# A change to a kernel

A Trainium2 kernel in Tile for eight cores. Each change is traced through the code before it is run; then its result is given, and at the end why.

## The inputs

From the reference program:

~~~python
kernel_name = 'mk_sandwich_d2_jaxref_r4_d745db'
~~~

The reference program's inputs, by name, type and shape, before any split over the cores:

~~~text
L0_attn_x: bfloat16 [4, 1024, 256]
L0_attn_wq: bfloat16 [256, 256]
L0_attn_bq: bfloat16 [256]
L0_attn_wk: bfloat16 [256, 256]
L0_attn_bk: bfloat16 [256]
L0_attn_wv: bfloat16 [256, 256]
L0_attn_bv: bfloat16 [256]
L0_attn_wo: bfloat16 [256, 256]
L0_attn_bo: bfloat16 [256]
L0_ffn_sg_w: bfloat16 [512, 256]
L0_ffn_su_w: bfloat16 [512, 256]
L0_ffn_sd_w: bfloat16 [256, 512]
L0_ffn_router_w: bfloat16 [8, 256]
L0_ffn_routing_bias: bfloat16 [8]
L0_ffn_wg: bfloat16 [8, 512, 256]
L0_ffn_wu: bfloat16 [8, 512, 256]
L0_ffn_wd: bfloat16 [8, 256, 512]
L1_attn_Wq: bfloat16 [256, 256]
L1_attn_bq: bfloat16 [256]
L1_attn_Wk: bfloat16 [256, 64]
L1_attn_bk: bfloat16 [64]
L1_attn_Wv: bfloat16 [256, 64]
L1_attn_bv: bfloat16 [64]
L1_attn_Wo: bfloat16 [256, 256]
L1_attn_bo: bfloat16 [256]
L1_ffn_gate_w: bfloat16 [8, 256]
L1_ffn_W1: bfloat16 [8, 384, 256]
L1_ffn_W2: bfloat16 [8, 256, 192]
L1_ffn_Ws1: bfloat16 [768, 256]
L1_ffn_Ws2: bfloat16 [256, 384]
~~~

## The kernel

This version passes the check below.

~~~python
import concourse.bass as bass
import concourse.tile as tile
from concourse import mybir
from concourse.masks import make_identity
BF = mybir.dt.bfloat16
F32 = mybir.dt.float32
FR = mybir.dt.float32r
ALU = mybir.AluOpType
ACT = mybir.ActivationFunctionType
AX = mybir.AxisListType
RG = [list(range(8))]
SHIFT = 160.0
def input_shard_spec():
    r8 = ("core_a", "core_b", "hbm")
    r4 = ("core_a", "core_b")
    return {
        "L0_attn_x": (None, r8, None),
        "L0_ffn_wg": (r8, None, None),
        "L0_ffn_wu": (r8, None, None),
        "L0_ffn_wd": (r8, None, None),
        "L0_ffn_sg_w": (r4, "hbm"),
        "L0_ffn_su_w": (r4, "hbm"),
        "L0_ffn_sd_w": ("hbm", r4),
        "L1_ffn_W1": (r8, None, None),
        "L1_ffn_W2": (r8, None, None),
    }
def kernel(tc, ins, outs):
    nc = tc.nc
    out = outs[0]
    with tc.sbuf_pool(name="cst", bufs=1) as cst, tc.sbuf_pool(name="wk", bufs=2) as wk, tc.sbuf_pool(
        name="wk3", bufs=3
    ) as wk3, tc.sbuf_pool(name="wk8", bufs=7) as wk8, tc.psum_pool(name="psc", bufs=2) as psc, tc.psum_pool(name="pgen", bufs=2) as pgen, tc.psum_pool(
        name="pacc", bufs=1
    ) as pacc, tc.psum_pool(name="pav", bufs=1) as pav:
        def ct(shape, dt, name):
            return cst.tile(shape, dt, name=name)
        with tc.manual_schedule():
            emit(tc, nc, ins, out, cst, wk, wk3, wk8, psc, pgen, pacc, pav)
def emit(tc, nc, ins, out, cst, wk, wk3, wk8, psc, pgen, pacc, pav):
    def ct(shape, dt, name):
        return cst.tile(shape, dt, name=name)
    kp = "(k p) n -> p k n"
    DMA = nc.sync.dma_start
    x0 = ct([128, 4, 256], BF, "x0")
    wkv = ct([128, 2, 512], BF, "wkv")
    bkvr = ct([1, 512], BF, "bkvr")
    bqr = ct([1, 256], BF, "bqr")
    bor = ct([1, 256], BF, "bor")
    wq0 = ct([128, 2, 256], BF, "wq0")
    wo0 = ct([128, 2, 256], BF, "wo0")
    sgu = ct([128, 3, 128], BF, "sgu")
    wg = ct([128, 4, 256], BF, "wg")
    wu = ct([128, 4, 256], BF, "wu")
    wd = ct([128, 2, 512], BF, "wd")
    row = "(o n) -> o n"
    DMA2 = nc.scalar.dma_start
    DMA(out=x0[:, 0, :], in_=ins["L0_attn_x"][0, :, :])
    DMA2(out=x0[:, 1, :], in_=ins["L0_attn_x"][1, :, :])
    DMA(out=x0[:, 2, :], in_=ins["L0_attn_x"][2, :, :])
    DMA2(out=x0[:, 3, :], in_=ins["L0_attn_x"][3, :, :])
    DMA2(out=wkv[:, :, 0:256], in_=ins["L0_attn_wk"][:, :].rearrange(kp, p=128))
    DMA(out=wkv[:, :, 256:512], in_=ins["L0_attn_wv"][:, :].rearrange(kp, p=128))
    DMA(out=bkvr[:, 0:256], in_=ins["L0_attn_bk"][:].rearrange(row, o=1))
    DMA(out=bkvr[:, 256:512], in_=ins["L0_attn_bv"][:].rearrange(row, o=1))
    DMA(out=wg[:], in_=ins["L0_ffn_wg"][0, :, :].rearrange(kp, p=128))
    DMA(out=wu[:], in_=ins["L0_ffn_wu"][0, :, :].rearrange(kp, p=128))
    DMA(out=wd[:], in_=ins["L0_ffn_wd"][0, :, :].rearrange(kp, p=128))
    DMA(out=sgu[:, 0, :], in_=ins["L0_ffn_sg_w"][:, :])
    DMA(out=sgu[:, 1, :], in_=ins["L0_ffn_su_w"][:, :])
    DMA(out=sgu[:, 2, :], in_=ins["L0_ffn_sd_w"][:, :])
    DMA(out=wq0[:], in_=ins["L0_attn_wq"][:, :].rearrange(kp, p=128))
    DMA(out=bqr[:], in_=ins["L0_attn_bq"][:].rearrange(row, o=1))
    DMA(out=wo0[:], in_=ins["L0_attn_wo"][:, :].rearrange(kp, p=128))
    DMA(out=bor[:], in_=ins["L0_attn_bo"][:].rearrange(row, o=1))
    rw = ct([8, 256], BF, "rw")
    rb = ct([128, 8], BF, "rb")
    gw = ct([8, 256], BF, "gw")
    DMA(out=rw[:], in_=ins["L0_ffn_router_w"][:, :])
    DMA(out=rb[:], in_=ins["L0_ffn_routing_bias"][:].partition_broadcast(128))
    DMA(out=gw[:], in_=ins["L1_ffn_gate_w"][:, :])
    wq1r = ct([128, 2, 256], BF, "wq1r")
    wk1r = ct([128, 2, 64], BF, "wk1r")
    wv1 = ct([128, 2, 64], BF, "wv1")
    wo1 = ct([128, 2, 256], BF, "wo1")
    bo1 = ct([128, 256], BF, "bo1")
    bv1 = ct([128, 64], BF, "bv1")
    brq = ct([4, 4, 32], BF, "brq")
    brk = ct([1, 4, 32], BF, "brk")
    def loads1():
        DMA(out=wq1r[:], in_=ins["L1_attn_Wq"][:, :].rearrange(kp, p=128))
        DMA(out=wk1r[:], in_=ins["L1_attn_Wk"][:, :].rearrange(kp, p=128))
        DMA(out=wv1[:], in_=ins["L1_attn_Wv"][:, :].rearrange(kp, p=128))
        DMA(out=brq[:, :, 0:16], in_=ins["L1_attn_bq"][:].rearrange("(h g d) -> g h d", h=4, g=4))
        DMA(out=brk[0:1, :, 0:16], in_=ins["L1_attn_bk"][:].rearrange("(o h d) -> o h d", o=1, h=4))
        DMA(out=wo1[:], in_=ins["L1_attn_Wo"][:, :].rearrange(kp, p=128))
        DMA(out=bo1[:], in_=ins["L1_attn_bo"][:].partition_broadcast(128))
        DMA(out=bv1[:], in_=ins["L1_attn_bv"][:].partition_broadcast(128))
    nhalf = ct([128, 1], F32, "nhalf")
    nc.gpsimd.memset(nhalf[:], -0.5)
    ident = ct([128, 128], BF, "ident")
    make_identity(nc, ident[:])
    ones = ct([1, 512], BF, "ones")
    nc.vector.memset(ones[:], 1.0)
    identf = ct([128, 128], F32, "identf")
    nc.vector.tensor_copy(identf[:], ident[:])
    mask = ct([128, 8], F32, "mask")
    with nc.allow_low_precision("0/1 mask"):
        nc.vector.reduce_sum(mask[:], ident[:].rearrange("p (h e) -> p h e", e=16), axis=AX.X)
    nc.vector.memset(brq[:], 0.0)
    nc.vector.memset(brk[:], 0.0)
    nc.vector.memset(brq[:, :, 16:17], -SHIFT)
    nc.vector.memset(brk[:, :, 16:17], 1.0)
    loads1()
    wo0f = ct([128, 2, 256], FR, "wo0f")
    wq1 = ct([128, 2, 4, 4, 32], BF, "wq1")
    wk1 = ct([128, 2, 4, 32], BF, "wk1")
    def gen(dt=F32, n=512):
        return pgen.tile([128, n], dt, name="gen")
    def sct():
        return psc.tile([128, 2, 512], F32, name="sc")
    def hop(n):
        for _ in range(n):
            yield
    def transp(dst, src, np_=128):
        nc.tensor.transpose(dst, src, ident[0:np_, 0:np_])
    def copy(act, o, s):
        if act:
            nc.scalar.copy(o, s)
        else:
            nc.vector.tensor_copy(o, s)
    def stats(src):
        st = wk8.tile([128, 6], F32, name="st")
        mv = wk8.tile([128, 2], F32, name="mv")
        ve = wk8.tile([128, 1], F32, name="ve")
        rs = wk8.tile([128, 1], F32, name="rs")
        nc.vector.bn_stats(st[:], src)
        nc.vector.bn_aggr(mv[:], st[:])
        nc.gpsimd.tensor_scalar(ve[:], mv[:, 1:2], 1e-5, 1.0, ALU.add, ALU.mult)
        nc.gpsimd.tensor_tensor(rs[:], ve[:], nhalf[:], ALU.pow)
        return mv, rs
    def ln_tile(dst, src, mv, rs):
        nc.vector.tensor_scalar(dst, src, mv[:, 0:1], rs[:], ALU.subtract, ALU.mult)
    def drain(g):
        for _ in g:
            pass
    def seq(*gs):
        for g in gs:
            yield from g
    def par(main, *sides):
        acc = [0.0] * len(sides)
        live = [True] * len(sides)
        for _ in main:
            for k, (g, rate) in enumerate(sides):
                acc[k] += rate
                while live[k] and acc[k] >= 1:
                    acc[k] -= 1
                    live[k] = next(g, "end") != "end"
            yield
        gs = [g for (g, _), l in zip(sides, live) if l]
        while gs:
            gs = [g for g in gs if next(g, "end") != "end"]
            yield
    warm = gen()
    for k in range(30):
        nc.tensor.matmul(warm[:, 0:128], ident[:], ident[:], start=True, stop=True)
    xT0 = ct([128, 2, 512], BF, "xT0")
    kvc = ct([128, 4, 2, 17], F32, "kvc")
    qT0 = ct([128, 2, 512], FR, "qT0")
    ln0 = [stats(x0[:, b, :]) for b in range(4)]
    def l0_in(b):
        xn = wk3.tile([128, 256], BF, name="xn")
        ln_tile(xn[:], x0[:, b, :], *ln0[b])
        tp = gen(BF, 1024)
        for kk in range(2):
            transp(tp[:, kk * 128 : kk * 128 + 128], xn[:, kk * 128 : kk * 128 + 128])
        copy(
            b % 2,
            xT0[:, :, b * 128 : b * 128 + 128],
            tp[:, 0:256].rearrange("p (k t) -> p k t", k=2),
        )
    def l0_kv(p):
        ps = sct()
        for i in range(2):
            b = 2 * p + i
            for kk in range(2):
                nc.tensor.matmul(
                    ps[:, i, :], xT0[:, kk, b * 128 : b * 128 + 128], wkv[:, kk, :], start=kk == 0, stop=False
                )
            nc.tensor.matmul(ps[:, i, :], ones[:, 0:128], bkvr[:], start=False, stop=True)
        kf = wk.tile([128, 2, 256], BF, name="ct")
        vf = wk.tile([128, 2, 2, 129], BF, name="kve")
        mn = wk.tile([128, 2, 256], F32, name="wb")
        ex = wk.tile([128, 2, 256], F32, name="wb1")
        nc.gpsimd.memset(vf[:, :, :, 128:129], 1.0)
        nc.scalar.activation(mn[:], ps[:, :, 0:256], ACT.Relu, scale=-1.0)
        nc.scalar.activation(ex[:], mn[:], ACT.Exp, scale=-1.0)
        nc.scalar.copy(vf[:, :, :, 0:128], ps[:, :, 256:512].rearrange("p b (j n) -> p b j n", j=2))
        nc.vector.scalar_tensor_tensor(kf[:], ps[:, :, 0:256], 0.0, ex[:], ALU.max, ALU.add)
        return kf, vf
    def l0_state(b, kf, vf):
        ps = gen()
        for j in range(2):
            nc.tensor.matmul(
                ps[:, j * 129 : j * 129 + 129],
                kf[:, b % 2, j * 128 : j * 128 + 128],
                vf[:, b % 2, j, :],
                start=j == 0,
                stop=True,
                skip_group_check=True,
            )
        tm = wk.tile([128, 2, 8, 16], F32, name="tm")
        p3 = ps[:, 0:258].rearrange("p (j n) -> p j n", j=2)
        nc.vector.tensor_tensor(
            tm[:],
            p3[:, :, 0:128].rearrange("p j (h e) -> p j h e", e=16),
            mask[:].unsqueeze(1).unsqueeze(3).to_broadcast([128, 2, 8, 16]),
            ALU.mult,
        )
        nc.vector.reduce_sum(kvc[:, b, :, 0:16], tm[:].rearrange("p j h e -> p j e h"), axis=AX.X)
        nc.vector.tensor_copy(kvc[:, b, :, 16], p3[:, :, 128])
    mym = [ct([128, n], BF, "mym%d" % i) for i, n in enumerate((1152, 768, 1536))]
    evm = [ct([128, 8, n], BF, "evm%d" % i) for i, n in enumerate((1152, 768, 1536))]
    mysh, evsh = mym[0][:, 0:384], evm[0][:, :, 0:384]
    myw = [mym[0][:, 384:1152], mym[1][:], mym[2][:, 0:768], mym[2][:, 768:1536]]
    evw = [evm[0][:, :, 384:1152], evm[1][:], evm[2][:, :, 0:768], evm[2][:, :, 768:1536]]
    myl = ct([128, 1280], BF, "myl")
    def w0_share():
        ps = pacc.tile([128, 1024], BF, name="acc")
        for k, a in enumerate((0, 2, 1)):
            transp(ps[:, k * 128 : k * 128 + 128], sgu[:, a, :])
        nc.scalar.copy(mysh[:, 0:256], ps[:, 0:256])
        nc.scalar.mul(mysh[:, 256:384], ps[:, 256:384], 0.5)
    def w0_expert(i):
        ps = (pav if i % 2 == 0 else pacc).tile([128, 1024], BF, name="av" if i % 2 == 0 else "acc")
        for kk in range(2):
            ks = slice(kk * 128, kk * 128 + 128)
            transp(ps[:, kk * 128 : kk * 128 + 128], wg[:, i, ks])
            transp(ps[:, 256 + kk * 128 : 384 + kk * 128], wu[:, i, ks])
            transp(ps[:, 512 + kk * 128 : 640 + kk * 128], wd[:, kk, i * 128 : i * 128 + 128])
        copy(i % 2 == 0, myw[i], ps[:, 0:768])
    def l0_q(j):
        ps = gen()
        js = slice(j * 128, j * 128 + 128)
        for kk in range(2):
            nc.tensor.matmul(ps[:], wq0[:, kk, js], xT0[:, kk, :], start=kk == 0, stop=False)
        nc.tensor.matmul(ps[:], bqr[:, js], ones[:], start=False, stop=True)
        mq = wk.tile([128, 512], F32, name="wb")
        eq = wk.tile([128, 512], F32, name="wb1")
        nc.scalar.activation(mq[:], ps[:], ACT.Relu, scale=-1.0)
        nc.scalar.activation(eq[:], mq[:], ACT.Exp, scale=-1.0)
        nc.vector.scalar_tensor_tensor(qT0[:, j, :], ps[:], 0.0, eq[:], ALU.max, ALU.add)
    l0_in(0)
    l0_in(1)
    l0_in(2)
    l0_in(3)
    kv0 = l0_kv(0)
    kv1 = l0_kv(1)
    w0_expert(0)
    w0_share()
    l0_state(0, *kv0)
    l0_state(1, *kv0)
    w0_expert(1)
    l0_state(2, *kv1)
    l0_state(3, *kv1)
    w0_expert(2)
    w0_expert(3)
    kva = ct([128, 8, 136], F32, "evl")
    dsts = [kva] + evm
    srcs = [kvc[:].rearrange("p b j e -> p (b j e)")] + [m[:] for m in mym]
    with tc.collective(replica_groups=RG, shared_outs=[e[:] for e in dsts], sems=4) as cc:
        incs = [
            cc.remote_dma_broadcast_einops(d[:], m, remote_sem=cc.sems[k], repeat="R p f -> S p R f")
            for k, (d, m) in enumerate(zip(dsts, srcs))
        ]
        for k, d in enumerate(dsts):
            cc.wait_inc(cc.sems[k], incs[k], acquire=[d[:]])
    def gather(dst, src):
        with tc.collective(replica_groups=RG, shared_outs=[dst[:]], sems=1) as cc:
            (rsem,) = cc.sems
            inc = cc.remote_dma_broadcast_einops(dst[:], src[:], remote_sem=rsem, repeat="R p f -> S p R f")
            cc.wait_inc(rsem, inc, acquire=[dst[:]])
    l0_q(0)
    l0_q(1)
    rwT = ct([128, 2, 8], F32, "rwT")
    gwT = ct([128, 2, 8], F32, "gwT")
    ps = gen(BF, 1024)
    for kk in range(2):
        ks = slice(kk * 128, kk * 128 + 128)
        transp(ps[:, kk * 8 : kk * 8 + 8], rw[:, ks], 8)
        transp(ps[:, 16 + kk * 8 : 24 + kk * 8], gw[:, ks], 8)
    nc.scalar.copy(rwT[:].rearrange("p k e -> p (k e)"), ps[:, 0:16])
    nc.scalar.copy(gwT[:].rearrange("p k e -> p (k e)"), ps[:, 16:32])
    nc.scalar.copy(wo0f[:], wo0[:])
    xr = ct([128, 4, 256], F32, "xr")
    xT = ct([128, 2, 512], BF, "xT")
    def chain(b, src, xin, rT, lg_of, act, lag):
        mv1, rs1 = stats(src)
        yield from hop(lag)
        t = wk.tile([128, 256], F32, name="ct")
        nmr = wk8.tile([128, 1], F32, name="nmr")
        nc.vector.scalar_tensor_tensor(t[:], src, rs1[:], xin, ALU.mult, ALU.add)
        nc.vector.scalar_tensor_tensor(nmr[:], mv1[:, 0:1], -1.0, rs1[:], ALU.mult, ALU.mult)
        mv2, rs2 = stats(t[:])
        nc.gpsimd.tensor_scalar(xr[:, b, :], t[:], 1.0, nmr[:], ALU.mult, ALU.add)
        yield from hop(lag)
        bt = slice(b * 128, b * 128 + 128)
        if rT is None:
            xf = wk.tile([128, 256], BF, name="xfb")
            ln_tile(xf[:], t[:], mv2, rs2)
            yield from hop(lag)
            ps = gen(BF, 1024)
            for kk in range(2):
                transp(ps[:, kk * 128 : kk * 128 + 128], xf[:, kk * 128 : kk * 128 + 128])
            copy(act, xT[:, :, bt], ps[:, 0:256].rearrange("p (k t) -> p k t", k=2))
            yield from hop(lag)
            return
        xf = wk.tile([128, 256], F32, name="xf")
        ln_tile(xf[:], t[:], mv2, rs2)
        yield from hop(lag)
        ps = gen()
        for kk in range(2):
            nc.tensor.transpose(ps[:, kk * 128 : kk * 128 + 128], xf[:, kk * 128 : kk * 128 + 128], identf[:])
        xTf = wk.tile([128, 2, 128], F32, name="tm")
        nc.vector.tensor_copy(xTf[:], ps[:, 0:256].rearrange("p (k t) -> p k t", k=2))
        if act:
            nc.scalar.copy(xT[:, :, bt], ps[:, 0:256].rearrange("p (k t) -> p k t", k=2))
        else:
            nc.gpsimd.tensor_copy(xT[:, :, bt], xTf[:])
        yield from hop(lag)
        ps = gen()
        for kk in range(2):
            nc.tensor.matmul(ps[:, 0:8], xTf[:, kk, :], rT[:, kk, :], start=kk == 0, stop=kk == 1)
        yield from lg_of(b, ps[:, 0:8])
    xw, wbs = {}, {}
    wts0 = [ct([128, 8], BF, "wts%d" % b) for b in range(4)]
    def bcast_w(dst, lhs, act):
        n = len(lhs)
        for q in range(0, n, 4):
            m = min(4, n - q)
            ps = gen()
            for k in range(m):
                nc.tensor.matmul(
                    ps[:, k * 128 : k * 128 + 128], lhs[q + k], ident[:], start=k == 0, stop=True, skip_group_check=True
                )
            copy(act, dst[:, q : q + m, :].rearrange("p e t -> p (e t)"), ps[:, 0 : m * 128])
            yield
    def small(n, dt=F32):
        return wk8.tile([128, 8], dt, name=n)
    def route0(act, lag=1):
        def f(b, lp):
            lg, th, pr, pm, m8 = small("lg"), small("th8"), small("pr"), small("pm"), small("m8")
            sm = wk8.tile([128, 1], F32, name="sm")
            wts = wts0[b]
            nc.vector.tensor_tensor(lg[:], lp, rb[:], ALU.add)
            nc.scalar.activation(th[:], lg[:], ACT.Tanh, scale=0.5)
            nc.vector.max(m8[:], lg[:])
            yield from hop(lag)
            nc.vector.tensor_scalar(pr[:], th[:], 1.0, None, ALU.add)
            nc.vector.scalar_tensor_tensor(pm[:], lg[:], m8[:, 1:2], pr[:], ALU.is_ge, ALU.mult)
            nc.vector.reduce_sum(sm[:], pm[:], axis=AX.X)
            nc.vector.reciprocal(sm[:], sm[:])
            nc.vector.tensor_scalar(wts[:], pm[:], sm[:], 0.5, ALU.mult, ALU.mult)
            yield
        return f
    def scale_x(b, act):
        wb = wk.tile([128, 8, 128], BF, name="wb")
        yield from bcast_w(wb, [wts0[b][:, e : e + 1].to_broadcast([128, 128]) for e in range(8)], act)
        xw[b] = wk.tile([128, 8, 2, 128], BF, name="xw")
        for e in range(8):
            nc.gpsimd.tensor_tensor(
                xw[b][:, e, :, :],
                xT[:, :, b * 128 : b * 128 + 128],
                wb[:, e : e + 1, :].to_broadcast([128, 2, 128]),
                ALU.mult,
            )
            if e % 2:
                yield
    def route1(act, lag):
        def f(b, lp):
            lg, pr, pm, m8, nm = small("lg"), small("pr"), small("pm"), small("m8"), small("th8")
            sm = wk8.tile([128, 1], F32, name="sm")
            wts = small("wts", BF)
            nc.vector.tensor_copy(lg[:], lp)
            nc.vector.max(m8[:], lg[:])
            nc.vector.tensor_scalar(nm[:], lg[:], m8[:, 0:1], None, ALU.subtract)
            nc.scalar.activation(pr[:], nm[:], ACT.Exp)
            yield from hop(lag)
            nc.vector.reduce_sum(sm[:], pr[:], axis=AX.X)
            nc.vector.scalar_tensor_tensor(pm[:], lg[:], m8[:, 1:2], pr[:], ALU.is_ge, ALU.mult)
            nc.vector.reciprocal(sm[:], sm[:])
            nc.vector.tensor_scalar(wts[:], pm[:], sm[:], 0.5, ALU.mult, ALU.mult)
            wr = wk.tile([128, 8, 64], BF, name="wr")
            nc.gpsimd.tensor_copy(wr[:], wts[:].unsqueeze(2).to_broadcast([128, 8, 64]))
            yield from hop(lag)
            lhs = []
            for p in range(4):
                for k in range(2):
                    lhs.append(wts[:, 2 * p + k : 2 * p + k + 1].to_broadcast([128, 128]))
                lhs.append(wr[:, 2 * p : 2 * p + 2, :].rearrange("p a c -> p (a c)"))
            wbs[b] = wk.tile([128, 12, 128], BF, name="wb1")
            yield from bcast_w(wbs[b], lhs, act)
        return f
    def ffn(units, silu, tiles, acc):
        n = len(units)
        hs = {}
        def gu(t):
            gl, ul, sc, _ = units[t]
            w = len(gl) * 128
            ps = tiles(t)
            first = True
            for side, lst in ((0, gl), (1, ul)):
                for s, (l0, l1, r0, r1) in enumerate(lst):
                    o = ps[:, side * w + s * 128 : side * w + s * 128 + 128]
                    nc.tensor.matmul(o, l0, r0, start=first, stop=False, skip_group_check=True)
                    nc.tensor.matmul(o, l1, r1, start=False, stop=True, skip_group_check=True)
                    first = False
            aa = wk3.tile([128, 256], BF, name="aa")
            hh = wk8.tile([128, 256], BF, name="hh")
            if silu:
                nc.scalar.activation(aa[:, 0:w], ps[:, 0:w], ACT.Silu)
            else:
                th = wk3.tile([128, 256], BF, name="th")
                nc.scalar.activation(th[:, 0:w], ps[:, 0:w], ACT.Tanh, scale=0.5)
                nc.vector.scalar_tensor_tensor(aa[:, 0:w], th[:, 0:w], 1.0, ps[:, 0:w], ALU.add, ALU.mult)
            if silu:
                nc.vector.scalar_tensor_tensor(hh[:, 0:w], aa[:, 0:w], 2.0, ps[:, w : 2 * w], ALU.mult, ALU.mult)
            else:
                nc.vector.tensor_tensor(hh[:, 0:w], aa[:, 0:w], ps[:, w : 2 * w], ALU.mult)
            if sc is not None:
                nc.gpsimd.tensor_tensor(hh[:, 0:w], hh[:, 0:w], sc, ALU.mult)
            hs[t] = hh
        def down(t):
            ds = units[t][3]
            hh = hs.pop(t)
            for s, d in enumerate(ds):
                nc.tensor.matmul(
                    acc[:],
                    hh[:, s * 128 : s * 128 + 128],
                    d,
                    start=(t == 0 and s == 0),
                    stop=(t == n - 1 and s == len(ds) - 1),
                    skip_group_check=True,
                )
        done = 0
        for t in range(n):
            gu(t)
            if t >= min(5, n - 2):
                for _ in range(2):
                    if done < t - 1:
                        down(done)
                        done += 1
            yield
        while done < n:
            down(done)
            done += 1
            yield
    def gen_tiles(t):
        return gen()
    def mix_tiles(t):
        return sct()[:, 0, :] if t % 2 else gen()
    accs = {}
    def ffn0(b, silu, tiles):
        bt = slice(b * 128, b * 128 + 128)
        x0r = (xT[:, 0, bt], xT[:, 1, bt])
        units = []
        for ip in range(2):
            g, u, d = [], [], []
            for i in (2 * ip, 2 * ip + 1):
                g.append((evsh[:, 2 * i, 0:128], evsh[:, 2 * i + 1, 0:128]) + x0r)
                u.append((evsh[:, 2 * i, 256:384], evsh[:, 2 * i + 1, 256:384]) + x0r)
                d.append(evsh[:, 2 * i : 2 * i + 2, 128:256])
            units.append((g, u, None, d))
        for ip in range(2):
            for e in range(8):
                xe = (xw[b][:, e, 0, :], xw[b][:, e, 1, :])
                g, u, d = [], [], []
                for i in (2 * ip, 2 * ip + 1):
                    W = evw[i]
                    g.append((W[:, e, 0:128], W[:, e, 128:256]) + x0r)
                    u.append((W[:, e, 256:384], W[:, e, 384:512]) + xe)
                    d.append(W[:, e, 512:768])
                units.append((g, u, None, d))
        accs[b] = pacc.tile([128, 256], F32, name="acc")
        yield from ffn(units, silu, tiles, accs[b])
    KV = ct([128, 8, 136], FR, "KV")
    def l0_out(b, act, lag):
        kvs = wk8.tile([128, 2, 17], F32, name="kvs")
        nc.vector.reduce_sum(
            kvs[:].rearrange("p j e -> p (j e)"),
            kva[:, :, b * 34 : b * 34 + 34].rearrange("p r f -> p f r"),
            axis=AX.X,
        )
        for j in range(2):
            nc.vector.tensor_tensor(
                KV[:, 2 * b + j, 0:128].rearrange("p (h e) -> p h e", e=16),
                mask[:].unsqueeze(2).to_broadcast([128, 8, 16]),
                kvs[:, j, 0:16].unsqueeze(1).to_broadcast([128, 8, 16]),
                ALU.mult,
            )
        nc.vector.tensor_tensor(
            KV[:, 2 * b : 2 * b + 2, 128:136],
            mask[:].unsqueeze(1).to_broadcast([128, 2, 8]),
            kvs[:, :, 16].unsqueeze(2).to_broadcast([128, 2, 8]),
            ALU.mult,
        )
        yield from hop(lag)
        ps = gen()
        for j in range(2):
            nc.tensor.matmul(
                ps[:, j * 136 : j * 136 + 136],
                qT0[:, j, b * 128 : b * 128 + 128],
                KV[:, b * 2 + j, :],
                start=j == 0,
                stop=True,
                skip_group_check=True,
            )
        zz = wk8.tile([128, 2, 8], F32, name="zz")
        z = wk8.tile([128, 2, 8], F32, name="z")
        pv = ps[:, 0:272].rearrange("p (j f) -> p j f", j=2)
        nc.vector.tensor_scalar(zz[:], pv[:, :, 128:136], 1e-6, None, ALU.add)
        nc.vector.reciprocal(z[:], zz[:])
        att = wk.tile([128, 256], F32, name="mn")
        nc.vector.tensor_tensor(
            att[:].rearrange("p (j h e) -> p j h e", j=2, e=16),
            pv[:, :, 0:128].rearrange("p j (h e) -> p j h e", e=16),
            z[:].unsqueeze(3).to_broadcast([128, 2, 8, 16]),
            ALU.mult,
        )
        yield from hop(lag)
        tp = gen()
        for j in range(2):
            nc.tensor.transpose(tp[:, j * 128 : j * 128 + 128], att[:, j * 128 : j * 128 + 128], identf[:])
        aT = wk.tile([128, 256], FR, name="ex")
        copy(act, aT[:], tp[:, 0:256])
        yield from hop(lag)
        ps = sct()[:, 0, :]
        for j in range(2):
            nc.tensor.matmul(ps[:, 0:256], aT[:, j * 128 : j * 128 + 128], wo0f[:, j, :], start=j == 0, stop=False)
        nc.tensor.matmul(ps[:, 0:256], ones[:, 0:128], bor[:], start=False, stop=True)
        yield
        yield from chain(b, ps[:, 0:256], x0[:, b, :], rwT, route0(act, lag), act, lag)
    bq1T = ct([128, 4], F32, "bq1T")
    bk1T = ct([128, 1], F32, "bk1T")
    s4 = ct([128, 4, 256], F32, "s4")
    kve, q1 = {}, {}
    def att_setup():
        nc.gpsimd.memset(wq1[:], 0.0)
        nc.gpsimd.memset(wk1[:], 0.0)
        for kk in range(2):
            nc.gpsimd.tensor_copy(
                wq1[:, kk, :, :, 0:16], wq1r[:, kk, :].rearrange("p (h g d) -> p g h d", h=4, g=4)
            )
            nc.gpsimd.tensor_copy(wk1[:, kk, :, 0:16], wk1r[:, kk, :].rearrange("p (h d) -> p h d", h=4))
        ps = gen(BF, 1024)
        transp(ps[:, 0:4], brq[:].rearrange("g h d -> g (h d)"), 4)
        transp(ps[:, 4:5], brk[:].rearrange("g h d -> g (h d)"), 1)
        nc.vector.tensor_copy(bq1T[:], ps[:, 0:4])
        nc.vector.tensor_copy(bk1T[:], ps[:, 4:5])
        yield
    def att_pre(b, lag):
        bt = slice(b * 128, b * 128 + 128)
        kvm = wk.tile([128, 196], BF, name="kvm")
        kve[b] = wk.tile([128, 8, 196], BF, name="kve")
        q1[b] = wk.tile([128, 4, 128], BF, name="q1")
        nc.gpsimd.memset(kvm[:, 128:196], 1.0)
        ps = gen()
        for kk in range(2):
            nc.tensor.matmul(
                ps[:, 0:128], wk1[:, kk, :, :].rearrange("p h d -> p (h d)"), xT[:, kk, bt], start=kk == 0, stop=kk == 1, skip_group_check=True
            )
        for kk in range(2):
            nc.tensor.matmul(ps[:, 128:192], xT[:, kk, bt], wv1[:, kk, :], start=False, stop=kk == 1, skip_group_check=True)
        nc.vector.tensor_scalar(kvm[:, 0:128], ps[:, 0:128], bk1T[:, 0:1], None, ALU.add)
        nc.vector.tensor_tensor(
            kvm[:, 128:196].rearrange("p (h e) -> p h e", e=17)[:, :, 0:16],
            ps[:, 128:192].rearrange("p (h d) -> p h d", d=16),
            bv1[:].rearrange("p (h d) -> p h d", d=16),
            ALU.add,
        )
        gather(kve[b], kvm)
        yield
        ps = gen()
        for g in range(4):
            for kk in range(2):
                nc.tensor.matmul(
                    ps[:, g * 128 : g * 128 + 128],
                    wq1[:, kk, g, :, :].rearrange("p h d -> p (h d)"),
                    xT[:, kk, bt],
                    start=(g == 0 and kk == 0),
                    stop=kk == 1,
                    skip_group_check=True,
                )
        nc.vector.tensor_tensor(
            q1[b][:],
            ps[:].rearrange("p (g t) -> p g t", g=4),
            bq1T[:].unsqueeze(2).to_broadcast([128, 4, 128]),
            ALU.add,
        )
        yield
    avs, ats = {}, {}
    def att(b, fill):
        av = avs[b] = pav.tile([128, 512], F32, name="av")
        ees = {}
        def score(t):
            c, hp = t // 2, t % 2
            ps = sct()
            for i in range(fill):
                nc.tensor.matmul(ps[:, i % 2, :], ident[:], xT0[:, 0, :], start=True, stop=True)
            for i in range(2):
                h = hp * 2 + i
                hs = slice(32 * h, 32 * h + 32)
                nc.tensor.matmul(
                    ps[:, i, :],
                    kve[b][hs, c, 0:128],
                    q1[b][hs, :, :].rearrange("p g t -> p (g t)"),
                    start=True,
                    stop=True,
                )
            ees[t] = wk3.tile([128, 2, 4, 128], BF, name="ee")
            nc.scalar.activation(
                ees[t][:].rearrange("p s g t -> p (s g t)"), ps[:].rearrange("p s n -> p (s n)"), ACT.Exp, scale=0.25
            )
        def value(t):
            c, hp = t // 2, t % 2
            ee = ees.pop(t)
            for i in range(8):
                h, g = 2 * hp + i // 4, i % 4
                o = (g * 4 + h) * 17
                nc.tensor.matmul(
                    av[:, o : o + 17],
                    ee[:, i // 4, i % 4, :],
                    kve[b][:, c, 128 + 17 * h : 145 + 17 * h],
                    start=(t == 0 and i == 0),
                    stop=(c == 7),
                    skip_group_check=True,
                )
        score(0)
        for t in range(16):
            if t < 15:
                score(t + 1)
            if t:
                value(t - 1)
            yield
        value(15)
        av = avs[b]
        a3 = av[:, 0:272].rearrange("p (n e) -> p n e", e=17)
        rc = wk.tile([128, 16], F32, name="rc")
        nc.vector.reciprocal(rc[:], a3[:, :, 16])
        at = ats[b] = wk.tile([128, 256], BF, name="att")
        nc.vector.tensor_tensor(
            at[:].rearrange("p (n e) -> p n e", e=16),
            a3[:, :, 0:16],
            rc[:].unsqueeze(2).to_broadcast([128, 16, 16]),
            ALU.mult,
        )
    def att_post(b, act, lag):
        yield from hop(lag)
        at = ats[b]
        tp = gen(BF, 1024)
        for j in range(2):
            transp(tp[:, j * 128 : j * 128 + 128], at[:, j * 128 : j * 128 + 128])
        aT = wk.tile([128, 256], BF, name="aT")
        copy(act, aT[:], tp[:, 0:256])
        yield from hop(lag)
        po = gen()
        for j in range(2):
            nc.tensor.matmul(po[:, 0:256], aT[:, j * 128 : j * 128 + 128], wo1[:, j, :], start=j == 0, stop=j == 1)
        nc.vector.tensor_tensor(s4[:, b, :], po[:, 0:256], bo1[:], ALU.add)
        yield
        yield from chain(b, s4[:, b, :], xr[:, b, :], gwT, route1(act, lag), act, lag)
    evl = ct([128, 8, 1280], BF, "evl")
    w1 = ct([128, 3, 256], BF, "wg")
    w2 = ct([128, 2, 256], BF, "wu")
    ws1 = ct([128, 6, 256], BF, "ws1")
    ws2 = ct([128, 2, 384], BF, "wd")
    s1T = ct([128, 2, 768], BF, "s1T")
    s2T = ct([128, 3, 256], BF, "s2T")
    w2t = ct([128, 4, 256], BF, "w2t")
    tails = ct([128, 2, 2, 8, 64], BF, "tails")
    def l1_loads():
        DMA(out=w1[:], in_=ins["L1_ffn_W1"][0, :, :].rearrange(kp, p=128))
        w2src = ins["L1_ffn_W2"][0, :, :].rearrange(kp, p=128)
        DMA(out=w2[:, :, 0:192], in_=w2src)
        DMA(out=w2[:, :, 192:256], in_=w2src[:, :, 128:192])
        DMA(out=ws1[:], in_=ins["L1_ffn_Ws1"][:, :].rearrange(kp, p=128))
        DMA(out=ws2[:], in_=ins["L1_ffn_Ws2"][:, :].rearrange(kp, p=128))
    def l1_weights():
        ps = gen(BF, 1024)
        for kk in range(2):
            ks = slice(kk * 128, kk * 128 + 128)
            o = kk * 128
            transp(ps[:, o : o + 128], w1[:, 0, ks])
            tb = 512 + kk * 128
            transp(ps[:, tb : tb + 128], w1[:, 1, ks])
            transp(ps[:, 256 + o : 384 + o], w1[:, 2, ks])
        nc.scalar.copy(myl[:, 0:256], ps[:, 0:256])
        yt = ps[:, 512:768].rearrange("p (k c) -> p k c", k=2)
        y2 = ps[:, 256:512].rearrange("p (k c) -> p k c", k=2)
        d0 = myl[:, 256:512].rearrange("p (k c) -> p k c", k=2)
        nc.scalar.copy(myl[:, 512:640].rearrange("p (k c) -> p k c", k=2), yt[:, :, 0:64])
        nc.scalar.copy(d0[:, :, 0:64], yt[:, :, 64:128])
        nc.scalar.copy(d0[:, :, 64:128], y2[:, :, 0:64])
        nc.scalar.copy(myl[:, 640:768].rearrange("p (k c) -> p k c", k=2), y2[:, :, 64:128])
        yield
        ps = gen(BF, 1024)
        for hh in range(2):
            transp(ps[:, hh * 128 : hh * 128 + 128], w2[:, hh, 0:128])
            transp(ps[:, 256 + hh * 128 : 384 + hh * 128], w2[:, hh, 128:256])
        nc.scalar.copy(myl[:, 768:1280], ps[:, 0:512])
        gather(evl, myl)
        yield
        for kk in range(2):
            ks = slice(kk * 128, kk * 128 + 128)
            ps = gen(BF, 1024)
            for m in range(6):
                transp(ps[:, m * 128 : m * 128 + 128], ws1[:, m, ks])
            nc.scalar.mul(s1T[:, kk, 0:384], ps[:, 0:384], 0.5)
            nc.scalar.copy(s1T[:, kk, 384:768], ps[:, 384:768])
            yield
        ps = gen(BF, 1024)
        for hh in range(2):
            for m in range(3):
                transp(ps[:, m * 256 + hh * 128 : m * 256 + hh * 128 + 128], ws2[:, hh, m * 128 : m * 128 + 128])
        nc.scalar.copy(s2T[:].rearrange("p m d -> p (m d)"), ps[:, 0:768])
        yield
    def l1_tails():
        for p in range(4):
            nc.gpsimd.tensor_copy(w2t[0:64, p, :], evl[0:64, 2 * p, 1024:1280])
            nc.gpsimd.tensor_copy(w2t[64:128, p, :], evl[64:128, 2 * p + 1, 1024:1280])
            nc.gpsimd.tensor_copy(tails[:, p // 2, p % 2, :, :], evl[:, :, 512 + p * 64 : 576 + p * 64])
            yield
    def ffn1(b, silu, tiles):
        bt = slice(b * 128, b * 128 + 128)
        xr0 = (xT[:, 0, bt], xT[:, 1, bt])
        wb = wbs[b]
        subs = []
        for m in range(3):
            ms = slice(m * 128, m * 128 + 128)
            gs = slice(384 + m * 128, 512 + m * 128)
            subs.append(((s1T[:, 0, gs], s1T[:, 1, gs]) + xr0, (s1T[:, 0, ms], s1T[:, 1, ms]) + xr0, s2T[:, m, :]))
        for p in range(4):
            for t in range(2):
                e = 2 * p + t
                subs.append(
                    (
                        (evl[:, e, 256:384], evl[:, e, 384:512]) + xr0,
                        (evl[:, e, 0:128], evl[:, e, 128:256]) + xr0,
                        evl[:, e, 768:1024],
                    )
                )
            pr = slice(2 * p, 2 * p + 2)
            subs.append(
                (
                    tuple(tails[:, 1, kk, pr, :].rearrange("p a c -> p (a c)") for kk in range(2)) + xr0,
                    tuple(tails[:, 0, kk, pr, :].rearrange("p a c -> p (a c)") for kk in range(2)) + xr0,
                    w2t[:, p, :],
                )
            )
        parts = [(0, 2), (2, 3)] + [(k, k + 2) for k in range(3, 15, 2)]
        units = []
        for a, z in parts:
            sc = None if a < 3 else wb[:, a - 3 : z - 3, :].rearrange("p a t -> p (a t)")
            s = subs[a:z]
            units.append(([k[0] for k in s], [k[1] for k in s], sc, [k[2] for k in s]))
        accs[b] = pacc.tile([128, 256], F32, name="acc")
        yield from ffn(units, silu, tiles, accs[b])
    def out_post(b):
        acc = accs[b]
        mv, rs = stats(acc[:])
        yield
        ys = wk.tile([128, 256], F32, name="ct")
        ob = wk.tile([128, 256], BF, name="ob")
        oall = ct([128, 8, 256], BF, "KV")
        ln_tile(ys[:], acc[:], mv, rs)
        nc.vector.tensor_tensor(ob[:], ys[:], xr[:, b, :], ALU.add)
        gather(oall, ob)
        yield
        DMA(out=out[b, :, :].rearrange("(r p) f -> p r f", p=128), in_=oall[:])
    def post0(b, act, lag):
        yield from hop(lag - 1)
        yield from chain(b, accs[b][:], xr[:, b, :], None, None, act, lag)
        yield from att_pre(b, lag)
    l1_loads()
    drain(
        par(
            l0_out(0, True, 1),
            (l0_out(1, True, 1), 1),
            (seq(hop(3), l0_out(2, True, 1)), 1),
            (seq(hop(3), l0_out(3, True, 1)), 1),
            (att_setup(), 0.5),
        )
    )
    drain(scale_x(0, True))
    drain(par(ffn0(0, True, mix_tiles), (scale_x(1, True), 0.4), (l1_weights(), 0.3)))
    drain(par(ffn0(1, True, mix_tiles), (post0(0, True, 2), 1), (scale_x(2, True), 0.4)))
    drain(
        par(
            att(0, 0),
            (ffn0(2, False, gen_tiles), 1.2),
            (post0(1, False, 2), 1),
            (scale_x(3, False), 0.5),
            (l1_tails(), 0.25),
        )
    )
    drain(par(att(1, 0), (ffn0(3, False, gen_tiles), 1.2), (post0(2, False, 2), 1), (att_post(0, False, 2), 1.3)))
    drain(
        par(
            att(2, 1),
            (post0(3, False, 2), 1),
            (att_post(1, False, 2), 1.3),
            (seq(ffn1(0, False, gen_tiles), out_post(0)), 0.7),
        )
    )
    drain(
        par(
            att(3, 1),
            (att_post(2, False, 2), 1.6),
            (seq(ffn1(1, False, gen_tiles), out_post(1)), 0.7),
        )
    )
    drain(par(att_post(3, True, 1), (ffn1(2, False, gen_tiles), 0.7)))
    drain(par(ffn1(3, True, mix_tiles), (out_post(2), 0.5)))
    drain(out_post(3))
~~~

## The check

Each version is built for the chip and then run in the instruction-level simulator with its race detector on. The run must end, and the outputs must be finite and agree with the reference within bounds. A version can fail by a data race, a semaphore race, a deadlock, NaN or inf, wrong values, a read of memory that it has not written, or a refusal by the build. The simulator fills memory that was never written with NaN and refuses most reads of bytes that still belong to an earlier tile. Tile gives a tile its slot at its first write; tiles of one tag take their slots in the order in which the code first writes them, while other ready work may be reordered; a deadlock over slots is found when the kernel is built. The race detector takes semaphore waits and drains, with what follows from them, as order. Queue order serves between TensorE's matmuls and transposes, except in the row-tile case below; on another engine it does not order a compute instruction's write after an earlier compute instruction's read, whatever the distance. It also counts as data races, when nothing orders them, two engines on one PSUM bank and 32-partition quadrant, reads included; two matmuls from different row tiles of one tiling mode into one bank and quadrant; and two Pool instructions in which different Q7 cores both read or both write the same 16 partitions, the cores being counted from each operand's start partition. A wait on an engine's compute instruction covers its earlier compute instructions. Most reads of SBUF or PSUM bytes last written under another tensor's name are refused, padding included.

## Change 1, to the kernel above

~~~diff
--- before.py
+++ after.py
@@ -10,6 +10,8 @@
 AX = mybir.AxisListType
 RG = [list(range(8))]
 SHIFT = 160.0
+DEN_LO = 1e-30
+DEN_HI = 1e30
 def input_shard_spec():
     r8 = ("core_a", "core_b", "hbm")
     r4 = ("core_a", "core_b")
@@ -103,6 +105,8 @@
     nc.vector.memset(ones[:], 1.0)
     identf = ct([128, 128], F32, "identf")
     nc.vector.tensor_copy(identf[:], ident[:])
+    onef = ct([128, 1], F32, "onef")
+    nc.vector.memset(onef[:], 1.0)
     mask = ct([128, 8], F32, "mask")
     with nc.allow_low_precision("0/1 mask"):
         nc.vector.reduce_sum(mask[:], ident[:].rearrange("p (h e) -> p h e", e=16), axis=AX.X)
@@ -597,7 +601,9 @@
             ALU.add,
         )
         yield
-    avs, ats = {}, {}
+    avs, ats, bads = {}, {}, {}
+    mxf = ct([128, 4, 32], F32, "wo0")
+    eef = ct([128, 2, 4, 128], BF, "x0")
     def att(b, fill):
         av = avs[b] = pav.tile([128, 512], F32, name="av")
         ees = {}
@@ -642,8 +648,25 @@
                 value(t - 1)
             yield
         value(15)
-        av = avs[b]
-        a3 = av[:, 0:272].rearrange("p (n e) -> p n e", e=17)
+        avc = avs[b] = wk.tile([128, 16, 17], F32, name="avc")
+        nc.vector.tensor_copy(avc[:].rearrange("p n e -> p (n e)"), av[:, 0:272])
+        d = avc[:, :, 16]
+        lim = wk.tile([128, 16], F32, name="lim")
+        bad = bads[b] = wk.tile([128, 16], F32, name="bad")
+        nc.vector.tensor_scalar(lim[:], d, DEN_LO, DEN_HI, ALU.max, ALU.min)
+        nc.vector.tensor_tensor(bad[:], lim[:], d, ALU.not_equal)
+    def att_safe(b, lag):
+        yield from hop(lag)
+        ps = gen()
+        nc.tensor.matmul(ps[0:1, 0:16], onef[:], bads[b][:], start=True, stop=True)
+        flag = wk.tile([1, 1], mybir.dt.int32, name="flag")
+        nc.vector.reduce_max(flag[:], ps[0:1, 0:16], axis=AX.X)
+        yield from hop(lag)
+        E = mybir.EngineType
+        rv = nc.values_load(flag[:], engines=[E.PE, E.Activation, E.DVE], min_val=0, max_val=2048)
+        with tc.If(rv > 0):
+            att_true_max(b)
+        a3 = avs[b]
         rc = wk.tile([128, 16], F32, name="rc")
         nc.vector.reciprocal(rc[:], a3[:, :, 16])
         at = ats[b] = wk.tile([128, 256], BF, name="att")
@@ -653,7 +676,45 @@
             rc[:].unsqueeze(2).to_broadcast([128, 16, 16]),
             ALU.mult,
         )
+    def att_true_max(b):
+        kv, q = kve[b], q1[b]
+        ps, av = sct(), gen()
+        nc.vector.memset(mxf[:], 0.0)
+        for g in range(4):
+            for h in range(4):
+                hs = slice(32 * h, 32 * h + 32)
+                for i in range(2):
+                    nc.tensor.matmul(
+                        ps[:, i, :], q[hs, g, :], kv[hs, 4 * i : 4 * i + 4, 0:128], start=True, stop=True
+                    )
+                nc.vector.reduce_max(mxf[:, h, 16:17], ps[:].rearrange("p s n -> p (s n)"), axis=AX.X)
+            nc.tensor.transpose(av[:, 0:128], mxf[:].rearrange("p h d -> p (h d)"), identf[:])
+            nc.vector.tensor_tensor(q[:, g, :], q[:, g, :], av[:, 0:128], ALU.subtract)
+        for c in range(8):
+            for hp in range(2):
+                for i in range(2):
+                    h = hp * 2 + i
+                    hs = slice(32 * h, 32 * h + 32)
+                    nc.tensor.matmul(
+                        ps[:, i, :], kv[hs, c, 0:128], q[hs, :, :].rearrange("p g t -> p (g t)"), start=True, stop=True
+                    )
+                nc.scalar.activation(
+                    eef[:].rearrange("p s g t -> p (s g t)"), ps[:].rearrange("p s n -> p (s n)"), ACT.Exp, scale=0.25
+                )
+                for i in range(8):
+                    h, g = 2 * hp + i // 4, i % 4
+                    o = (g * 4 + h) * 17
+                    nc.tensor.matmul(
+                        av[:, o : o + 17],
+                        eef[:, i // 4, i % 4, :],
+                        kv[:, c, 128 + 17 * h : 145 + 17 * h],
+                        start=(c == 0 and hp == 0 and i == 0),
+                        stop=(c == 7),
+                        skip_group_check=True,
+                    )
+        nc.vector.tensor_copy(avs[b][:].rearrange("p n e -> p (n e)"), av[:, 0:272])
     def att_post(b, act, lag):
+        yield from att_safe(b, lag)
         yield from hop(lag)
         at = ats[b]
         tp = gen(BF, 1024)
~~~

### Trace

1. The hunks in order.
 - Two float constants, DEN_LO and DEN_HI.
 - `onef`, a [128,1] F32 constant, set by a DVE memset.
 - Dict `bads`; `mxf` (512 B) in cst tag "wo0"; `eef` (2048 B) in cst tag "x0".
 - The tail of `att`: av goes to `avc` (wk), then `lim` and `bad` (wk).
 - New `att_safe`: a gen bank, wk tag "flag", a register load on three engines, an If, then the old division.
 - New `att_true_max`: one sc pair, one gen bank, mxf, eef, and an in-place write of q1[b].
 - `att_post` now begins with `att_safe(b, lag)`.

2. `onef`: `nc.vector.memset(onef[:], 1.0)` runs in setup, and its only reader is the PE matmul in `att_safe`. It is written under its own name first. Closed.

3. Space: does the growth fit? In bytes per partition, unpadded:
 - cst: 26292 through wk1; xT0, kvc and qT0 bring 32980; mym, evm and myl 97748; the "evl" tag 118228; through wts0 124564; KV 128916; s4 and the biases 133032; ws1 through tails 146856.
 - wk: 22024 x 2 = 44048. wk3: 3584 x 3 = 10752. wk8: 1000 x 7 = 7000.
 - Total before: 208656. New: onef 4, avc 2 x 1088, lim and bad 2 x 64 each, flag 2 x 4, together 2444, which gives 211100.
 - If every tile is rounded up to 32 bytes: cst +180, wk +104 (kvm and flag), wk8 +184 x 7 = 1288. That gives 212672.
 The Trainium skill's SBUF page gives about 208 KiB usable, which is 212992. The sum fits with little left. It is tight, and an unseen reservation by the builder could matter, but the printed lines fit. The reused tags "x0" and "wo0" add nothing: 2048 in 2048 and 512 in 1024.

4. Reused tags: are x0 and wo0 dead by then? The last read of wo0 is `nc.scalar.copy(wo0f[:], wo0[:])`. The last read of x0 is `x0[:, b, :]` as xin in l0_out's chain. Both are emitted before the first `att_safe`. Inside the If, mxf gets a full memset before the strided reduce_max writes and the transpose, and eef is written whole by the Exp before its matmul. A first If that is skipped leaves nothing needed later, because each block rewrites both. Closed.

5. Tail of `att`: `tensor_copy(avc, av[:, 0:272])` comes after value(15), and the 16 column groups of 17 cover exactly 0 to 271. `d` is F32 in SBUF. The clip and `not_equal` both start at partition 0, so the two SBUF inputs share a quadrant. The pav bank is now free after the copy, earlier than before. Closed.

6. Slots: kve and q1 have two slots and now live into the next phase. Is kve[2] first written before the reads of kve[0] in `att_true_max(0)`?
 - In the att(1) phase, post0(2) has rate 1 and lag 2. Call 1 is the hop, 2 the stats, 4 t, 6 xf, 8 the transposes, 10 the gather into kve[2], 11 q1[2]. These are ticks 10 and 11.
 - att_post(0) has rate 1.3. Calls 1 and 2 hop, 3 makes flag, 4 hops, 5 emits the If and the division. After tick 4 the rate sum is 5.2, so call 5 falls in tick 4.
 The If comes before the gather by six ticks. The att(2) phase has the same counts for b=1 and kve[3]. avc and bad have two slots, and avc for b=2 is made only after att_safe(1). No slot cycle.

7. Other tags under the added delay. "ct" has two slots: post0's t lives over ticks 4 to 6, and att_post's t (calls 12 to 14) over ticks 10 to 11, while out_post uses its own within one call. "wb1": wbs[2] needs wbs[0] released, and ffn1(0) is drained in the phase before; wbs[3] needs wbs[1], likewise drained. Each ffn1(b) starts in a phase after the one that sets wbs[b]. Closed.

8. PSUM slots: `ps, av = sct(), gen()` inside the If. At tick 4 each earlier score has its Exp emitted in the same call, and no generator holds a gen tile across a yield; the flag bank is read by reduce_max before its hop. The banks stay 4+2+1+1 = 8. Closed.

9. The flag: the F32 matmul of onef (M=1) and bads (N=16) gives counts from 0 to 128, within max_val 2048. `reduce_max` reads one PSUM input and writes int32 to SBUF, with the count exact. A maximum is no low-precision sum. `values_load` names PE, Activation and DVE, and the block holds only nc.tensor, nc.scalar and nc.vector instructions, so no engine branches without the value. The DVE-to-DVE read of flag needs a semaphore, since the Trainium skill's VectorE page says the drain alone does not make it visible; Tile supplies every semaphore.

10. If the block runs: do matmuls of different row tiles meet in one bank? In the max loop h=0 and h=1 both write ps[:, i, :], but `reduce_max` over both banks lies between and waits on the first pair. The next pair waits on its read. In the second loop i=0 and i=1 use different banks, and hp=1 waits on the Exp. The av bank has transposes, each read by the subtraction before the next, then full-K matmuls. Ordered.

11. Values in the block: row 32h+16 of q holds -SHIFT and kv's row 16 holds 1. The transpose puts mxf[:, h, 16] on partition 32h+16 and zero elsewhere, so the subtraction shifts each score by its maximum. The bf16 rounding is common to numerator and denominator and cancels. The first av matmul alone has start=True; the PSUM page's rule lets later groups overwrite on cleared bits in disjoint columns. Column o=(g*4+h)*17 matches n in a3. Right.

12. Is it taken? The passing kernel already divides by these sums under the fixed shift of 160*0.25 = 40. With modest scores a sum is near 1024*e^-40, about 4e-15, well inside 1e-30 to 1e30. The skipped path then divides avc exactly as the old code divided av.

13. Weighing: no fault follows from the printed lines. The riskiest new access is the late read of kve[b] and q1[b] in the If, closed by the tick count of 4 against 10. The remaining risks are the thin space margin and the If inside a manual schedule, both with the builder. The forecast is a pass.

Verdict before the run: it passes the check (chance of passing: 72 in 100).

### Result

The version passed the check.

## Why change 1 passed

A near version deadlocked:

~~~text
concourse.bass_interp.DeadlockException: Deadlock detected!
Tile ee_2204 (needed by I-2203, BassTileConditionalBlock from kernel.py::665) is waiting for a slot of tag 'ee' (without tag= or offset=, a tile's tag is its name) of pool 'wk3' (bufs=3); only 2 of that tag's slots are held (by ee_2121, ee_2153), but this control-flow block can't start until as many are free as its body uses.
If the tiles on a line above must be live at the same time, raise bufs= for their tag or give some of them another tag.
Core 0, ins I-2493, InstReciprocal from kernel.py::669 deadlocked waiting for instruction I-2491, InstTensorCopy from kernel.py::719 to complete in instruction I-2493
[cut]
~~~

From that version to this one (the hunks that bear on the fault; 2 others are left out):

~~~diff
--- before.py
+++ after.py
@@ -702,7 +699,6 @@
                         ps[:, i, :], kv[hs, c, 0:128], q[hs, :, :].rearrange("p g t -> p (g t)"), start=True, stop=True
                     )
-                ee = wk3.tile([128, 2, 4, 128], BF, name="ee")
                 nc.scalar.activation(
-                    ee[:].rearrange("p s g t -> p (s g t)"), ps[:].rearrange("p s n -> p (s n)"), ACT.Exp, scale=0.25
+                    eef[:].rearrange("p s g t -> p (s g t)"), ps[:].rearrange("p s n -> p (s n)"), ACT.Exp, scale=0.25
                 )
                 for i in range(8):
@@ -711,5 +707,5 @@
                     nc.tensor.matmul(
                         av[:, o : o + 17],
-                        ee[:, i // 4, i % 4, :],
+                        eef[:, i // 4, i % 4, :],
                         kv[:, c, 128 + 17 * h : 145 + 17 * h],
                         start=(c == 0 and hp == 0 and i == 0),
~~~

The risk is slots for the conditional block. The message states the rule: a control-flow block "can't start until as many are free as its body uses". In the near version the body made a new `ee` with `wk3`'s tag 'ee' (bufs=3) for every `c` and `hp`. In `att(1)` at tick 4, `score(4)` and `value(2)` have been emitted, so two `ee` tiles, those of scores 3 and 4 (likely `ee_2121` and `ee_2153`), stay held until `value(3)` and `value(4)`. Those are emitted after the If, so likely they cannot free slots for it. One slot was free, and the body needed more. The `InstReciprocal` behind the block then waited for its `InstTensorCopy`.

Here `eef = ct([128, 2, 4, 128], BF, "x0")` and `mxf` with tag "wo0" take constant slots whose earlier tiles were last read in `l0_out` and by `wo0f`'s copy, all emitted before the first If. `ps, av = sct(), gen()` asks one slot each of two-slot tags. Every `score` emits its Exp in the call that takes `sc`, and no generator keeps a `gen` tile across a yield. So nothing the block waits for is released only after it. Whether the test's data ever enters the arm is not run to a printed result; likely it is skipped.

On a chip. No chip run of this version is shown, and a pass in the simulator leaves that open.

The trace in hindsight. The forecast was right. Step 8 decided it, with step 4: the block's PSUM tiles and the two constant tags have holders released by work emitted earlier. Neither step gave the message's rule that the block waits for all its body's slots at once, but both closed the slots that rule concerns. The result settles the thin space margin and the builder's acceptance of the If in the manual schedule, both left open in step 13. Step 12's estimate of modest scores, so that the arm is skipped, rested on a guess; nothing printed shows which way the branch went.

To carry over. When tiles are put inside a Tile If between pipelined work, count for each tag the slots held by readers emitted after the block; by the message, the rest must be enough for the slots (at most `bufs`) that the tiles first written in the body use, before it can start.
